# A change to a kernel

A Trainium2 kernel in raw Bass. Each change is traced through the code before it is run; then its result is given, and at the end why.

## The inputs

From the reference program:

~~~python
kernel_name = 'mk_xattn_ffn_d4_seqx_r4_a17d77'
~~~

The reference program's inputs, by name, type and shape:

~~~text
x: float32 [8, 256, 256]
ctx_1024: float32 [8, 77, 256]
fside_SxS2_0: float32 [256, 77]
L0_xattn_Wq: float32 [16, 256, 16]
L0_xattn_bq: float32 [16, 16]
L0_xattn_Wk: float32 [16, 256, 16]
L0_xattn_bk: float32 [16, 16]
L0_xattn_Wv: float32 [16, 256, 16]
L0_xattn_bv: float32 [16, 16]
L0_xattn_Wo: float32 [256, 256]
L0_xattn_bo: float32 [256]
L0_ffn_w1: float32 [1024, 256]
L0_ffn_conv_w: float32 [1024, 1, 3]
L0_ffn_conv_b: float32 [1024]
L0_ffn_w2: float32 [256, 1024]
L1_xattn_Wq: float32 [256, 256]
L1_xattn_Wk: float32 [256, 256]
L1_xattn_Wv: float32 [256, 256]
L1_xattn_Wp: float32 [256, 256]
L1_xattn_bp: float32 [256]
L1_xattn_ln_g: float32 [16]
L1_xattn_ln_b: float32 [16]
L1_ffn_in_proj_w: float32 [768, 256]
L1_ffn_in_proj_b: float32 [768]
L1_ffn_out_w: float32 [256, 256]
L1_ffn_out_b: float32 [256]
L1_ffn_gate_w: float32 [8, 256]
L1_ffn_gate_b: float32 [8]
L1_ffn_w1: float32 [8, 1024, 256]
L1_ffn_b1: float32 [8, 1024]
L1_ffn_w2: float32 [8, 256, 1024]
L1_ffn_b2: float32 [8, 256]
L1_ffn_ln1_g: float32 [256]
L1_ffn_ln1_b: float32 [256]
L1_ffn_ln2_g: float32 [256]
L1_ffn_ln2_b: float32 [256]
L2_xattn_Wq: float32 [256, 256]
L2_xattn_Wkv: float32 [256, 512]
L2_xattn_Wo: float32 [256, 256]
L2_xattn_rel_bias: float32 [32, 16]
L2_ffn_signatures_raw: float32 [64, 256]
L2_ffn_knot_values: float32 [8]
L2_ffn_temperature: float32 [1]
L2_ffn_compress_w1: float32 [256, 64]
L2_ffn_compress_b1: float32 [64]
L2_ffn_compress_w2: float32 [64, 2]
L2_ffn_compress_b2: float32 [2]
L2_ffn_spline_w1: float32 [64, 2, 16]
L2_ffn_spline_b1: float32 [64, 16]
L2_ffn_spline_w2: float32 [64, 16, 1]
L2_ffn_spline_b2: float32 [64, 1]
L2_ffn_directions: float32 [64, 256]
L2_ffn_norm_gamma: float32 [256]
L2_ffn_norm_beta: float32 [256]
L2_ffn_output_scale: float32 [1]
L3_ffn_weight: float32 [256, 256]
~~~

## The kernel

This version passes the check below. Parts that the changes do not touch are left out, as marked.

~~~python
import itertools
from contextlib import ExitStack
import numpy as np
import concourse.bass as bass
from concourse import mybir
F32 = mybir.dt.float32
BF16 = mybir.dt.bfloat16
U32 = mybir.dt.uint32
ALU = mybir.AluOpType
ACT = mybir.ActivationFunctionType
AX = mybir.AxisListType
P = 128
B = 8
S = 256
T = S // P
NT = B * T
D = 256
# ... lines 18 to 20 left out
DH = D // H
HC = H // C
HB = 4
FF = 1024
FC = FF // P
E = 8
G = 128
NTILES = 64
NCL = 8
TPC = NTILES // NCL
GRID = 16
COMP = 64
KNOTS = 8
BUCKETS = 32
NREL = S + S2 - 1
TABLE = 3 * GRID + GRID + 1 + D
# ... lines 37 to 43 stand in the diff
    out = (rel > 0).astype(np.int32) * half
    rel = np.abs(rel)
    far = np.log(np.maximum(rel, 1).astype(np.float32) / np.float32(exact)) / np.float32(np.log(128 / exact))
    far = exact + (far * np.float32(half - exact)).astype(np.int32)
    return out + np.where(rel < exact, rel, np.minimum(far, half - 1))
PACK0 = dict(ident=P, ones=P, blk=HC, iota=NTILES,
# ... lines 50 to 61 left out
class Chain:
    def __init__(self, eng, sem):
        self.eng, self.sem, self.base, self.reg, self.per, self.n = eng, sem, 0, None, 0, 0
    def begin(self, reg, per):
        self.reg, self.per, self.n = reg, per, 0
# ... lines 67 to 70 left out
    def inc(self, ins):
        ins.then_inc(self.sem, 1)
        self.n += 1
        if self.reg is None:
            self.base += 1
            self.n = 0
# ... lines 77 to 81 left out
    def link(self, ins):
        self.inc(ins)
        self.sync()
def program(nc, pack0, pack1, pack2, x_in, ctx_in, ctxT_in, w1T_in, w2T_in, ew1_in, ew2_in, out):
    with ExitStack() as ctx:
        def sb(name, shape, dt=F32):
            return ctx.enter_context(nc.sbuf_tensor(name, shape, dt))
        def sem(name):
            return ctx.enter_context(nc.semaphore(name))
        def sems(stage, *names):
            return {"stage": stage, **{n: sem(f"{stage}_{n}") for n in names}}
        X = sb("X", [P, NT, D])
# ... lines 94 to 98 left out
        big = sb("big", [P, 4 * NT * D])
# ... lines 100 to 102 left out
        PS = ctx.enter_context(nc.psum_tensor("PS", [P, 8, 512], F32))
        assert N2 + KEEP0 <= N0, (N2 + KEEP0, N0)
        w = {}
        for tensor, pack, at in ((W0, PACK0, 0), (W1, PACK1, 0), (W0, PACK2, KEEP0)):
# ... lines 107 to 109 left out
        ident, ones, blk, iota = w["ident"], w["ones"], w["blk"], w["iota"]
        def kc(name, n):
            return w[name].rearrange("p (c n) -> p c n", c=C)
        def bank(b, n=512, at=0, parts=P):
            return PS[0:parts, b, at:at + n]
        class Cut:
            def __init__(self, tensor, at=0, end=None):
                self.t, self.at, self.end = tensor, at, end
            def __call__(self, n, parts=P, dt=F32):
                words = n if dt != BF16 else n // 2
                v = self.t[0:parts, self.at:self.at + words]
                self.at += words
                assert self.end is None or self.at <= self.end, (self.at, self.end)
                assert self.at <= self.t.shape[1], self.at
                return v.bitcast(BF16) if dt == BF16 else v
# ... lines 125 to 150 left out
        def stage_end(eng, name):
            eng.drain().then_inc(stage_done, 1)
            eng.wait_ge(stage_done, 4 * stage_number[name])
        def stage_left(eng):
            eng.drain().then_inc(stage_done, 1)
# ... lines 156 to 170 left out
        CHUNKS = [min(P * c, HS - P) for c in range(NCH)]
# ... lines 172 to 175 left out
        for c in range(NCH):
            at, done = CHUNKS[c], (CHUNKS[c - 1] + P if c else 0)
# ... lines 178 to 184 left out
        F_END = 3 * C * FF + FC * (S + 2) + FC * 3 * P
# ... lines 186 to 197 left out
        F_END = C * FF + FC * D + (C * FF + FC * D) // 2 + FC * (S + 2) + FC * 3 * P
# ... lines 199 to 208 left out
        cut = Cut(big, C * FF + FC * D, F_END)
# ... lines 210 to 215 left out
        cut.at = C * FF + FC * D + (C * FF + FC * D) // 2 + FC * (S + 2)
# ... lines 217 to 237 left out
        at_ = sems("att", "w_centered", "k_psum", "v_psum", "v_kept", "vb_zero", "vb_done", "ring_full", "ring_free",
                   "var_ready", "rstd_ready", "z_ready", "s_full", "s_free", "max_ready", "sub_ready", "p_ready",
                   "o_full", "on_ready", "ot_full", "ot_ready", "y_full", "y_done",
                   "ksq_ready", "kvar_ready", "kr_ready", "kn_ready", "kb_ready", "qsq_ready", "qvar_ready", "qr_ready", "qn_ready", "xb_ready", "vb_done_too")
        AHEAD = {0: 2, 1: 3, 2: 2}
        KR_EARLY = 2
        def extras(lay, u):
            i, odd = divmod(u, 2)
            j = i + AHEAD[lay]
            if lay != 1:
                early = [("q" if odd else "z", j)] if j < B else []
                return early + ([("rs" if odd else "rz", i - 2)] if lay == 2 and i >= 2 else [])
            if not odd:
                return [("z", j)] if j < B else []
            first = [("kt", j - 1), ("qt", j - 1)] if j - 1 < B else []
            return first + ([("q", j)] if j < B else [])
# ... lines 254 to 265 left out
        ring = {}
# ... lines 267 to 320 left out
        def att_dve(v, ch, lay):
# ... lines 322 to 326 left out
            def scores(u):
# ... lines 328 to 386 left out
            def keys_kept():
                for n in range(4):
                    m, half = n // 2, n % 2
                    v.wait_ge(s["k_psum"], 4 * lay + n + 1)
                    for w2 in range(2):
                        dst = a_KB[lay][:, m, w2, 4 * half:4 * half + 4, :].rearrange("p b s -> p (b s)")
                        src = bank(n, 4 * S2)
# ... lines 394 to 433 left out
            for u in range(NT + 1):
# ... lines 435 to 456 left out
                    rows_summed(v, ch, i + 4)
                if lay == 2 and not odd and i + 3 < B:
# ... lines 459 to 464 stand in the diff
                    residual(u - 1)
                j = i + AHEAD[lay] + 1
# ... lines 467 to 469 left out
                    z_of(j)
                if lay == 2 and odd and i >= 1:
# ... lines 472 to 477 stand in the diff
            ch.link(v.tensor_reduce(a_kvar[:, n * 2 * H:(n + 1) * 2 * H],
                                    a_ksq[:, n * 2 * D:(n + 1) * 2 * D].rearrange("p (g d) -> p g d", d=DH), AX.X, ALU.add))
# ... lines 480 to 483 left out
        def vb_zeroed(g, lay):
            g.memset(a_VB[lay].rearrange("p c k b d -> p (c k b d)"), 0.0).then_inc(at_["vb_zero"], 1)
        def v_ones(g, lay):
            g.memset(a_V[lay][:, :, :, DH:DH + 1].rearrange("p h b d -> p (h b) d"), 1.0).then_inc(at_["vb_zero"], 1)
        def key_rstd(g, j):
            g.wait_ge(at_["kvar_ready"], j // 2 + 1)
            g.tensor_tensor(a_kr[:, j * H:(j + 1) * H], a_kvar[:, j * H:(j + 1) * H], neghalf[0:S2, 0:H],
                            ALU.pow).then_inc(at_["kr_ready"], 1)
# ... lines 492 to 502 left out
        def att_pool(g, lay):
# ... lines 504 to 507 left out
            def biased(j):
                bias = w["bo0" if lay == 0 else "bp1"].unsqueeze(1).broadcast_to([P, T, D])
                g.wait_ge(s["z_ready"], SAMPLE(lay, j) + 1)
                xs = X[:, T * j:T * j + T, :]
                g.tensor_tensor(xs, xs, bias, ALU.add).then_inc(s["xb_ready"], 1)
            def rstd_of(j):
                sample_rstd(g, lay, j)
            def row_rstd(k):
                g.wait_ge(route["var_ready"], k + 1)
                shifted_power(g, r_rstd[k % 2], r_shift[k % 2], r_ve[k % 2], r_mv[k % 2]).then_inc(route["rstd_ready"], 1)
            def row_based(k):
                g.wait_ge(route["z_kept"], k + 1)
                xs = X[:, T * k:T * k + T, :]
                g.tensor_tensor(xs, xs, w["nb"].unsqueeze(1).broadcast_to([P, T, D]), ALU.add)
            def subtracted(u):
                sc3 = a_sc[lay][u % 3].rearrange("p (h s) -> p h s", h=H)
                g.wait_ge(s["max_ready"], S_FREE(lay, u))
                g.tensor_tensor(sc3, sc3, a_mx[u % 3].unsqueeze(2).broadcast_to([P, H, S2]),
                                ALU.subtract).then_inc(s["sub_ready"], 1)
# ... lines 527 to 595 left out
        def extra_kept(a, lay, kind, j):
# ... lines 597 to 611 left out
            elif kind == "qt":
                a.activation(a_QT[lay][j % 2], bank(b).rearrange("p (c n) -> p c n", c=C), ACT.Identity,
                             bias=a_gq[:, 1:2], scale=a_gq[:, 0:1]).then_inc(s["ring_free"], 1)
# ... lines 615 to 626 left out
        def att_act(a, lay):
            s = at_
            scale = {0: DH ** -0.5, 1: 1.0, 2: 1.0}[lay]
            def taken(*key):
                a.wait_ge(s["ring_full"], ring[(lay,) + key] + 1)
            def extra(kind, j):
                extra_kept(a, lay, kind, j)
            def exps(u):
                a.wait_ge(s["sub_ready"], PTILE(lay, u) + 1)
                a.activation(a_sc[lay][u % 3], a_sc[lay][u % 3], ACT.Exp, scale=scale).then_inc(s["p_ready"], 1)
            def probs(u, g):
                taken("p", u, g)
                n = 4 if g < 2 else 2
                a.activation(a_PT[lay][u % 2][:, 4 * g:4 * g + n, :], bank(ring_bank(lay, "p", u, g), n * P).rearrange("p (c n) -> p c n", c=n),
                             ACT.Copy).then_inc(s["ring_free"], 1)
            def z_made(j):
                a.wait_ge(s["ring_full"], ring[(lay, "z", j - 2)] + 1)
                a.wait_ge(s["rstd_ready"], SAMPLE(lay, j) + 1)
                for t in range(T):
                    ins = a.activation(a_z[lay][j % 2][:, t, :], X[:, T * j + t, :], ACT.Identity,
                                       bias=a_shift[j % 2][:, t:t + 1], scale=a_rstd[j % 2][:, t:t + 1])
                ins.then_inc(s["z_ready"], 1)
            def row_normed(k):
                a.wait_ge(route["rstd_ready"], k + 1)
                for t in range(T):
                    ins = a.activation(r_Z[:, T * k + t, :], X[:, T * k + t, :], ACT.Identity,
                                       bias=r_shift[k % 2][:, t:t + 1], scale=r_rstd[k % 2][:, t:t + 1])
                ins.then_inc(route["z_kept"], 1)
            def outs(u):
                a.wait_ge(s["ot_full"], PTILE(lay, u) + 1)
                a.activation(a_OT[lay], bank(6 + u % 2, D).rearrange("p (c n) -> p c n", c=C), ACT.Copy).then_inc(s["ot_ready"], 1)
# ... lines 658 to 665 left out
            if lay == 0:
                a.wait_ge(s["v_psum"], 6)
                a.activation(w["bo0"], bank(7, D), ACT.Copy)
                a.activation(w["bp1"], bank(7, D, D), ACT.Copy).then_inc(s["w_centered"], 1)
            exps(0)
            if lay == 1:
                extra("kt", 1)
                extra("qt", 1)
                a.wait_ge(ffn0["o_psum"], B)
            for u in range(NT + 1):
# ... lines 676 to 680 left out
                if u < NT:
                    probs(u, 2)
# ... lines 683 to 688 stand in the diff
                    z_made(i + 3)
                if lay == 2 and not odd and i >= 2:
                    row_normed(i - 2)
                if u < NT:
# ... lines 693 to 703 stand in the diff
                    ins = pe.matmul(bank(b, D, r * D, S2), CTXT[:, k, 2 * n + r, :], wt[:, k, :], start=(k == 0), stop=(k == C - 1))
            return ins
        def keys_made(pe, lay, n, b):
            wk = kc(f"wk{lay}", D)
            m, half = n // 2, n % 2
# ... lines 709 to 715 left out
            ins.then_inc(at_["k_psum"], 1)
        def values_made(pe, lay, n, b):
            by_position(pe, kc(f"wv{lay}", D), b, n).then_inc(at_["v_psum"], 1)
        def ring_taken(pe, lay, *key):
            n = ring[(lay,) + key]
            if n >= 2:
                pe.wait_ge(at_["ring_free"], n - 1)
            return 4 + n % 2
        def extra_made(pe, lay, kind, j):
# ... lines 725 to 732 left out
            elif kind == "rz":
                pe.wait_ge(route["z_kept"], j + 1)
# ... lines 735 to 737 left out
            elif kind == "rs":
                pe.wait_ge(s["ring_free"], ring[(lay, "rz", j)] + 1)
# ... lines 740 to 767 left out
        def att_pe(pe, lay):
# ... lines 769 to 786 left out
            def extra(kind, j):
                extra_made(pe, lay, kind, j)
            def scores(u):
# ... lines 790 to 871 left out
            for u in range(NT + 1):
# ... lines 873 to 883 left out
                if lay == 0 and u == NT:
                    pe.wait_ge(s["s_free"], S_FREE(0, NT - 1))
                    pe.wait_ge(ffn0["wsum_ready"], 2)
                    pe.matmul(bank(0, 2), ones, f_tot, start=True, stop=True).then_inc(ffn0["wsum_psum"], 1)
                if u >= 1:
                    projected(u - 1)
                if u < NT:
                    outputs(u, 2).then_inc(s["o_full"], 1)
# ... lines 892 to 900 stand in the diff
        f_w1q = cut(C * FF, dt=BF16).rearrange("p (c n) -> p c n", c=C)
        f_w2q = cut(FC * D, dt=BF16).rearrange("p (c n) -> p c n", c=FC)
        f_G = cut(FC * (S + 2)).rearrange("p (f s) -> p f s", f=FC)
        cut = Cut(W1)
# ... lines 905 to 909 left out
        cut = Cut(scr)
# ... lines 911 to 930 left out
        ffn0 = sems("ffn0", "wsum_ready", "wsum_psum", "taps_ready", "w_ready", "wide1_ready", "zT_psum", "zT_ready", "h_psum", "g_ready", "y_psum", "silu_ready", "amax_ready", "amaxT_psum",
# ... lines 932 to 940 left out
        def weight_sum(v, n):
# ... lines 942 to 945 left out
            v.tensor_reduce(f_tot[:, n:n + 1], (f_w1, f_w2)[n], AX.X, ALU.add,
                            apply_absolute_value=True).then_inc(ffn0["wsum_ready"], 1)
        def weight_means(v, ch):
            v.wait_ge(ffn0["wsum_psum"], 1)
            ch.link(v.tensor_scalar(f_mean, bank(0, 2), 1.0 / (FF * D), 1e-5, ALU.mult, ALU.max))
            ch.link(v.reciprocal(f_inv, f_mean))
        def weight_rounded(v, n):
            src = (f_w1, f_w2)[n]
            v.tensor_scalar(src, src, f_inv[:, n:n + 1], ROUND, ALU.mult, ALU.add).then_inc(ffn0["wsum_ready"], 1)
        def weight_signs(a, n):
            a.wait_ge(ffn0["wsum_ready"], 3 + n)
            a.activation((f_w1q, f_w2q)[n].rearrange("p c n -> p (c n)"), (f_w1, f_w2)[n], ACT.Sign,
                         bias=f_round[:, 1:2]).then_inc(ffn0["w_ready"], 1)
# ... lines 959 to 1262 left out
        cut = Cut(big)
# ... lines 1264 to 1267 left out
        cut = Cut(scr, FF * C + FC * D)
# ... lines 1269 to 1274 left out
        two = lambda view: [view() for _ in range(2)]
        cut = Cut(scr)
# ... lines 1277 to 1300 left out
        SHARE = sb("SHARE", [P, NT, 2])
# ... lines 1302 to 1315 left out
        cut = Cut(scr, 8192)
# ... lines 1317 to 1320 left out
        cut = Cut(scr, work_end[2] + KB_WORDS + V_WORDS)
# ... lines 1322 to 1327 left out
        qkv = sems("qkv", "var_ready", "rstd_ready", "z_ready", "zT_psum", "zT_ready", "qkv_psum", "q_evac", "v_evac", "z_kept", "bias_psum", "bias_ready")
        samp = sems("samp", "row8_ready", "eb2_psum", "eb2_kept", "v_loaded", "prod_ready", "b_dve", "b_pe", "sub_ready", "exp_ready",
                    "vprod_ready", "d_psum", "cT_ready", "y_full", "y_taken", "var_ready", "rstd_ready", "x1_ready", "xT_psum", "xT_ready",
                    "top_ready", "texp_ready", "sel_ready", "slot_ready")
        rows_zeroed, rows_moved = sem("rows_zeroed"), sem("rows_moved")
        moe = sems("moe", "xT_psum", "xT_ready", "h_psum", "h_act", "h_dve", "y_psum", "y_dve", "y_sent")
# ... lines 1334 to 1337 left out
        def clocked(pe, b, n, at=0):
            size = 512 - at
            for _ in range(n):
                pe.matmul(bank(b, size, at), identb[:, :], identb[:, :].unsqueeze(1).broadcast_to([P, size // P, P]), start=True, stop=True)
        def tiles(i, t=0, n=1):
# ... lines 1343 to 1874 left out
        def moe_dve(v, ch):
# ... lines 1876 to 1878 left out
            def ordered():
                at = SLOT[:, :].rearrange("p (n k) -> p k n", k=2)
                part = SHARE[:, :, :].rearrange("p n k -> p k n")
# ... lines 1882 to 1943 left out
        def lower_added(g, half):
            b = slice(half * B // 2, (half + 1) * B // 2)
            samples = lambda m: m.rearrange("p (b t) d -> p b t d", t=T)[:, b, :, :]
# ... lines 1947 to 1994 left out
        def last_sent(eng):
            stores = eng.value_load(GROUPS[0:1, 3 * E:3 * E + 1], min_val=1, max_val=MAX_GROUPS)
            eng.wait_ge(last_stored, 16 * stores + 16)
            eng.sem_inc(moe["y_sent"], 1)
        VALUE_BANKS = (6, 7, 5, 6)
        def norm2_act(a):
# ... lines 2001 to 2003 left out
            for n in range(4):
                m, half = n // 2, n % 2
                a.wait_ge(at_["k_psum"], 8 + n + 1)
# ... lines 2007 to 2009 left out
                ins.then_inc(at_["kb_ready"], 1)
        def norm2_pe(pe):
            pe.wait_ge(in_w2, 32)
            for n in range(4):
                if n == 3:
                    pe.wait_ge(at_["v_kept"], 8 + 1)
                values_made(pe, 2, n, VALUE_BANKS[n])
            for n in range(4):
# ... lines 2018 to 2024 stand in the diff
        r_pick = cut(NT * NTILES)
        r_comp = cut(NT * 2).rearrange("p (n j) -> p n j", n=NT)
        r_ohc, r_ohl, r_eq, r_sel = (cut(NT * NCL).rearrange("p (n c) -> p n c", n=NT) for _ in range(4))
        r_m = cut(NT)
        r_ix = cut(NT)
        cut = Cut(W1, P, P + PACK1["in_w"] + PACK1["in_b"] + PACK1["out_w"])
        r_SC = cut(NT * NS).rearrange("p (n k) -> p n k", n=NT)
# ... lines 2032 to 2040 left out
        r_h = sb("r_h", [COMP, B * S])[:, :]
        r_temp = csmall(1)
        g_unread = csmall(1)
# ... lines 2044 to 2050 stand in the diff
            raw = w["sig"][0:NTILES, :]
            ch.inc(v.tensor_scalar(r_q, raw, 0.3, None, ALU.is_gt))
            ch.link(v.tensor_scalar(r_ql, raw, -0.3, None, ALU.is_lt))
            v.tensor_tensor(r_q, r_q, r_ql, ALU.subtract).then_inc(s["sig_ready"], 1)
            v.wait_ge(s["sig_psum"], 1)
            sig_ps = bank(4, C * NTILES)
            ch.link(v.tensor_reduce(r_cs, sig_ps.rearrange("p (c n l) -> p c n l", c=C, n=NCL), AX.X, ALU.add))
            ch.inc(v.tensor_copy(r_sigT[:, :, NCL:NS], sig_ps.rearrange("p (c n) -> p c n", c=C)))
            ch.link(v.tensor_scalar(r_sigT[:, :, 0:NCL], r_cs, 0.0, None, ALU.is_gt))
            ch.link(v.tensor_scalar(r_cs, r_cs, 0.0, None, ALU.is_lt))
            v.tensor_tensor(r_sigT[:, :, 0:NCL], r_sigT[:, :, 0:NCL], r_cs, ALU.subtract).then_inc(s["sigT_ready"], 1)
        def signatures_pe(pe):
            s = route
            pe.wait_ge(s["sig_ready"], 1)
# ... lines 2065 to 2140 stand in the diff
        b_oT, b_osT = (cut(B * P).rearrange("p (i n) -> p i n", i=B) for _ in range(2))
        b_y = cut(T * D).rearrange("p (t d) -> p t d", t=T)
        b_ln = {}
        for kind in "scf":
# ... lines 2145 to 2155 left out
        cut = Cut(W1, P + PACK1["in_w"] + PACK1["in_b"] + PACK1["out_w"])
# ... lines 2157 to 2168 left out
        tail = sems("tail", "var_ready", "rstd_ready", "cz_ready", "fz_ready", "par_psum", "o_psum", "o_ready",
# ... lines 2170 to 2192 left out
        def last_weights_dve(v, ch, part):
# ... lines 2194 to 2207 left out
            v.tensor_copy(h_wide, h_wsc.unsqueeze(2).broadcast_to([P, C, P])).then_inc(tail["w_ready"], 1)
        def last_weights_pe(pe):
            pe.wait_ge(tail["w_ready"], 1)
            for o in range(C):
                for c in range(C):
                    pe.transpose(bank(0).bitcast(BF16)[:, c * D + o * P:c * D + (o + 1) * P],
                                 h_wb[:, o, c * P:(c + 1) * P], identb[:, :])
                ins = pe.transpose(bank(1, P, o * P), h_wide[:, o, :], ident)
            ins.then_inc(qkv["bias_psum"], 1)
        def last_weights_act(a):
            a.wait_ge(qkv["bias_psum"], 2)
            a.activation(h_w3T, bank(0).bitcast(BF16)[:, 0:C * D].rearrange("p (c n) -> p c n", c=C), ACT.Copy)
# ... lines 2220 to 2246 stand in the diff
                    ch.inc(v.bn_stats(stats[:, t, :], src(t)))
                ch.sync()
                for t in range(T):
                    ins = v.bn_aggr(mv_[:, t, :], stats[:, t, :])
                    if kind != "s":
                        ch.inc(ins)
# ... lines 2253 to 2256 left out
            def curve(i):
                mv_ = b_ln["s"][1]
                v.wait_ge(*at("y_psum", i + 1))
                if i:
                    v.wait_ge(*at("x1_ready", i))
                stats_of("s", lambda t: bank(i % 2, D, t * D))
                v.wait_ge(s["var_ready"], b_var["s", i])
                for t in range(T):
                    ins = v.scalar_tensor_tensor(out=b_y[:, t, :], in0=bank(i % 2, D, t * D), scalar=mv_[:, t, 0:1], in1=w["ng"],
                                                 op0=ALU.subtract, op1=ALU.mult)
                ins.then_inc(s["y_used"], 1)
# ... lines 2268 to 2280 left out
            def rotated(i):
# ... lines 2282 to 2284 left out
                v.reciprocal(h_inv, h_sc[i % 2]).then_inc(s["am_ready"], 1)
            def ternary(i):
                v.wait_ge(s["y3_psum"], i + 1)
                if i >= 2:
                    v.wait_ge(s["x_ready"], i - 1)
                for t in range(T):
# ... lines 2291 to 2297 stand in the diff
                    curve_added(j)
                if 1 <= j <= B:
                    mixed(j - 1)
                if j + 1 < B:
                    curve(j + 1)
# ... lines 2303 to 2331 left out
        def tail_act(a):
            s = tail
            def normed(kind, i, z, src):
# ... lines 2335 to 2338 left out
                for t in range(T):
                    ins = a.activation(z[:, t, :], src(t), ACT.Identity, bias=nmr_[:, t:t + 1], scale=rstd_[:, t:t + 1])
                ins.then_inc(s[kind + "z_ready"], 1)
            def turned(kind, i):
# ... lines 2343 to 2352 stand in the diff
                if 1 <= j <= B:
                    normed("f", j - 1, f3_z, lambda t: bank(4, D, t * D))
                if j < B:
                    turned("c", j)
                if 1 <= j <= B:
                    turned("f", j - 1)
                    a.activation(rows(j - 1), bank(4).rearrange("p (t d) -> p t d", t=T), ACT.Copy).then_inc(s["x2_ready"], 1)
                if j < B:
                    a.wait_ge(s["h_psum"], j + 1)
                    a.activation(c_aT, bank(3, S, 0, S2), ACT.Gelu_apprx_tanh).then_inc(s["h_ready"], 1)
                if 0 <= j - 2 < B:
# ... lines 2364 to 2369 left out
                    a.activation(h_qb, h_q, ACT.Identity, bias=h_round[:, 1:2]).then_inc(s["q_ready"], 1)
                    a.wait_ge(s["qT_psum"], i + 1)
                    a.activation(h_qT, bank(3, S, S).bitcast(BF16).rearrange("p (c s) -> p c s", c=C),
                                 ACT.Copy).then_inc(s["qT_ready"], 1)
        def tail_pe(pe):
# ... lines 2375 to 2381 stand in the diff
                    pe.wait_ge(*at("y_used", i - 1))
                for t in range(T):
                    lanes = slice(t * NTILES, (t + 1) * NTILES)
                    pe.matmul(bank(i % 2, D, t * D), ident, r_Z[:, T * i + t, :], start=True, stop=False)
                    if t:
                        pe.wait_ge(*at("half_psum", i + 1))
                    ins = pe.matmul(bank(i % 2, D, t * D), b_osT[lanes, i, :], w["table"][lanes, NPAR:TABLE], start=False, stop=True)
                    if t == 0:
                        ins.then_inc(s["half_psum"], 1)
                ins.then_inc(s["y_psum"], 1)
            def turn(kind, i):
# ... lines 2393 to 2395 left out
                    pe.wait_ge(*at(kind + "_ready", i))
                for t in range(T):
# ... lines 2398 to 2421 stand in the diff
                if 1 <= j <= B:
                    turn("f", j - 1)
                if j < B:
# ... lines 2425 to 2431 left out
                    for t in range(T):
                        pe.matmul(bank(4, D, t * D), ident, X[:, T * j + t, :], start=True, stop=False)
                        if t == 0:
                            pe.wait_ge(s["h_ready"], j + 1)
# ... lines 2436 to 2465 left out
        def out_sp(sp):
            for i in range(B):
                sp.wait_ge(tail["x_ready"], i + 1)
# ... lines 2469 to 2497 left out
        def _(g):
# ... lines 2499 to 2508 left out
            stage_end(g, "att1")
            qkv_pool(g)
            stage_end(g, "qkv")
            samp_pool(g)
            stage_end(g, "samp")
            moe_pool(g)
# ... lines 2515 to 2523 stand in the diff
            a.wait_ge(in_ctx, 16)
            a.wait_ge(in_w0, 16)
            att_act(a, 0)
            stage_end(a, "att0")
            ffn0_act(a)
            stage_left(a)
            att_act(a, 1)
            stage_end(a, "att1")
            qkv_act(a)
            stage_end(a, "qkv")
            samp_act(a)
            stage_end(a, "samp")
            moe_act(a)
# ... lines 2537 to 2545 stand in the diff
            pe.wait_ge(in_ctx, 16)
            pe.wait_ge(in_w0, 16)
            att_pe(pe, 0)
            stage_end(pe, "att0")
            ffn0_pe(pe)
            stage_left(pe)
# ... lines 2552 to 2554 left out
            stage_end(pe, "qkv")
            samp_pe(pe)
            stage_end(pe, "samp")
            moe_pe(pe)
            stage_end(pe, "moe")
# ... lines 2560 to 2568 stand in the diff
            ch = Chain(v, dve_chain)
            v.wait_ge(in_w0, 16)
            v.wait_ge(in_x, 16)
            ch.inc(v.tensor_copy(identb[:, :], ident))
            att_dve(v, ch, 0)
            stage_end(v, "att0")
# ... lines 2575 to 2577 left out
            stage_end(v, "att1")
            qkv_dve(v, ch)
            stage_end(v, "qkv")
            samp_dve(v, ch)
            stage_end(v, "samp")
            moe_dve(v, ch)
# ... lines 2584 to 2592 stand in the diff
def _row(a):
    a = a.reshape(1, -1)
# ... lines 2595 to 2611 left out
def kernel(**inputs):
# ... lines 2613 to 2618 left out
    parts0 = dict(
        ident=np.eye(P, dtype=np.float32), ones=np.ones((P, P), np.float32),
        blk=(np.arange(P)[:, None] // DH == np.arange(HC)[None, :]).astype(np.float32),
        iota=_all(np.arange(NTILES, dtype=np.float32)),
# ... lines 2623 to 2630 left out
    parts1 = dict(
        before=np.triu(np.ones((P, P), np.float32), 1),
# ... lines 2633 to 2638 left out
        onehot=_pad((relative_bucket(rel)[None, :] == np.arange(BUCKETS)[:, None]).astype(np.float32)),
# ... lines 2640 to 2643 left out
    parts2 = dict(
# ... lines 2645 to 2647 left out
        oscale=_all(a["L2_ffn_output_scale"]), cw1=_rows(a["L2_ffn_compress_w1"]),
        cb1=_pad(a["L2_ffn_compress_b1"][:, None]), cw2=_pad(a["L2_ffn_compress_w2"]), cb2=_all(a["L2_ffn_compress_b2"]),
        table=np.concatenate([spline, spline], 0), ng=_all(a["L2_ffn_norm_gamma"]), nb=_all(a["L2_ffn_norm_beta"]),
# ... lines 2651 to 2658 left out
    args, sent = [], {}
    for name, array in arrays.items():
        sent[name] = np.ascontiguousarray(array)
        args.append(nc.dram_tensor(name, array.shape, F32, kind="ExternalInput").ap())
    args.append(nc.dram_tensor("out", (B, S, D), F32, kind="ExternalOutput").ap())
# ... lines 2664 to 2666 left out
~~~

## The check

Each version is built for the chip and then run in the instruction-level simulator with its race detector on. The run must end, and the outputs must be finite and agree with the reference within bounds. A version can fail by a data race, a semaphore race, a deadlock, NaN or inf, wrong values, a read of memory that it has not written, or a refusal by the build. The simulator fills memory that was never written with NaN and refuses most reads of bytes that still belong to an earlier tile.

## Change 1, to the kernel above

~~~diff
--- before.py
+++ after.py
@@ -37,7 +37,7 @@
 EPS = 1e-5
 ROUND = 1.5 * 2.0 ** 23
 NORMS = ("ffn0", "norm2", "spline", "ctx3", "ffn3")
-STAGES = ("att0", "ffn0", "att1", "qkv", "samp", "moe", "att2", "gates", "tail")
+STAGES = ("att0", "ffn0", "att1", "qkv", "samp", "moe", "att2", "tail")
 def relative_bucket(rel):
     half = BUCKETS // 2
     exact = half // 2
@@ -459,6 +459,21 @@
                     rows_added(v, ch, i + 3)
                 if lay == 2 and u in (9, 10, 11):
                     last_weights_dve(v, ch, u - 9)
+                if lay == 2 and u == 12:
+                    gate_constants(v, ch)
+                    gate_scores_kept(v, 3)
+                    gate_args(v, *PARTS[0], r_SC[:, :, 0:NCL])
+                if lay == 2 and u == 13:
+                    calibrated(v, ch, *PARTS[0], 0)
+                if lay == 2 and u == 14:
+                    first_max(v, ch, *PARTS[0], r_ohc)
+                    cluster_picked(v, ch, *PARTS[0])
+                    gate_args(v, *PARTS[0], r_sel)
+                if lay == 2 and u == 15:
+                    calibrated(v, ch, *PARTS[0], 1)
+                    first_max(v, ch, *PARTS[0], r_ohl)
+                if lay == 2 and u == NT:
+                    tile_onehot(v, *PARTS[0])
                 if u + 2 < NT:
                     scores(u + 2)
                 if u >= 1:
@@ -472,6 +487,8 @@
                     row_stats(i - 1)
             if lay == 2:
                 row_stats(B - 1)
+                late_gates(v, ch, 1)
+                late_gates(v, ch, 2)
         def key_vars(v, ch, n):
             s = at_
             v.wait_ge(s["ksq_ready"], n + 1)
@@ -683,6 +700,10 @@
                 if u + 1 < NT:
                     exps(u + 1)
                 i, odd = divmod(u, 2)
+                if lay == 2 and u in (12, 14):
+                    gate_exp(a, (u - 12) // 2)
+                if lay == 2 and u == NT - 1:
+                    compressed_act(a, 0, EARLY)
                 if lay == 2 and u == 0:
                     z_made(2)
                 if lay == 2 and odd and i + 3 < B:
@@ -693,11 +714,20 @@
                     for kind, j in extras(lay, u):
                         extra(kind, j)
             if lay == 2:
-                for u in range(NT, NT + 4):
-                    if u == NT + 2:
-                        row_normed(B - 1)
-                    for kind, j in extras(lay, u):
-                        extra(kind, j)
+                extra("rz", B - 2)
+                gate_exp(a, 2)
+                row_normed(B - 1)
+                extra("rs", B - 2)
+                extra("rz", B - 1)
+                gate_exp(a, 3)
+                extra("rs", B - 1)
+                last_weights_act(a)
+                onehots_kept(a, 0)
+                gate_exp(a, 4)
+                compressed_act(a, EARLY, NT)
+                gate_exp(a, 5)
+                a.wait_ge(route["cp_ready"], 1)
+                a.activation(r_comp, r_comp, ACT.Tanh).then_inc(gates["tanh_ready"], 1)
         def by_position(pe, wt, b, n):
             for r in range(2):
                 for k in range(C):
@@ -892,9 +922,24 @@
                     for kind, j in extras(lay, u):
                         extra(kind, j)
             if lay == 2:
-                for u in range(NT, NT + 4):
-                    for kind, j in extras(lay, u):
-                        extra(kind, j)
+                extra("rz", B - 2)
+                extra("rs", B - 2)
+                last_weights_pe(pe)
+                clocked(pe, 3, 2)
+                extra("rz", B - 1)
+                clocked(pe, 3, 4)
+                extra("rs", B - 1)
+                pe.wait_ge(gates["onehot_ready"], 1)
+                onehots_turned(pe, range(0, 4), True)
+                compressed_pe(pe, 0, EARLY, 1)
+                pe.wait_ge(s["ring_free"], ring[2, "rs", B - 1] + 1)
+                parameters(pe, 0)
+                clocked(pe, 3, 6)
+                compressed_pe(pe, EARLY, NT, 2)
+                pe.wait_ge(gates["onehot_ready"], 2)
+                onehots_turned(pe, range(4, 6), False)
+                pe.wait_ge(gates["arg_ready"], 6)
+                clocked(pe, 0, 18)
         cut = Cut(big)
         f_w1 = cut(C * FF)
         f_w2 = cut(FC * D)
@@ -2018,7 +2063,7 @@
                 keys_made(pe, 2, n, n)
         NS = NCL + NTILES
         r_Z = big[:, 3 * NT * D:4 * NT * D].rearrange("p (n d) -> p n d", n=NT)
-        cut = Cut(big, 0, F_END)
+        cut = Cut(big, NT * D, 2 * NT * D)
         g_v, g_val = (cut(NT * NCL) for _ in range(2))
         g_in = cut(NT * NCL * (KNOTS - 1)).rearrange("p (n k) -> p n k", k=KNOTS - 1)
         r_OH = cut(NT * NTILES).rearrange("p (n c l) -> p n c l", n=NT, c=NCL)
@@ -2044,7 +2089,10 @@
         r_dk = csmall(KNOTS)
         route = sems("route", "sig_ready", "sig_psum", "sigT_ready", "var_ready", "rstd_ready", "z_kept",
                      "h_ready", "comp_psum", "cp_ready")
-        gates = sems("gates", "arg_ready", "exp_ready")
+        gates = sems("gates", "arg_ready", "exp_ready", "onehot_ready", "tanh_ready")
+        PARTS = ((0, 8), (8, 12), (12, 16))
+        EARLY = 10
+        COMP_AT = 300
         def signatures_dve(v, ch):
             s = route
             v.wait_ge(in_w2, 32)
@@ -2065,76 +2113,101 @@
             for c in range(C):
                 ins = pe.transpose(bank(4, NTILES, c * NTILES), r_q[:, c * P:(c + 1) * P], ident[0:NTILES, 0:NTILES])
             ins.then_inc(s["sig_psum"], 1)
-        def compressed_act(a):
+        def compressed_act(a, n0, n1):
+            h = r_h[:, n0 * P:n1 * P]
+            a.activation(h, h, ACT.Gelu, bias=w["cb1"][0:COMP, :]).then_inc(route["h_ready"], 1)
+            a.activation(g_unread, ident[:, 0:1], ACT.Exp)
+        def compressed_pe(pe, n0, n1, part):
             s = route
-            a.activation(r_h, r_h, ACT.Gelu, bias=w["cb1"][0:COMP, :]).then_inc(s["h_ready"], 1)
-        def compressed_pe(pe):
-            s = route
-            pe.wait_ge(s["h_ready"], 1)
-            for n in range(NT):
-                ins = pe.matmul(bank(3, 2, 2 * (n % T * B + n // T)), r_h[:, n * P:(n + 1) * P], w["cw2"][0:COMP, :], start=True, stop=True)
+            pe.wait_ge(s["h_ready"], part)
+            for n in range(n0, n1):
+                ins = pe.matmul(bank(6, 2, COMP_AT + 2 * (n % T * B + n // T)), r_h[:, n * P:(n + 1) * P], w["cw2"][0:COMP, :],
+                                start=True, stop=True)
             ins.then_inc(s["comp_psum"], 1)
         def compressed_dve(v):
             s = route
-            v.wait_ge(s["comp_psum"], 1)
+            v.wait_ge(s["comp_psum"], 2)
             cb2 = w["cb2"].unsqueeze(1).broadcast_to([P, NT, 2])
-            v.tensor_tensor(r_comp, bank(3, NT * 2).rearrange("p (n j) -> p n j", n=NT), cb2, ALU.add).then_inc(s["cp_ready"], 1)
-        def gates_dve(v, ch):
-            s = gates
+            v.tensor_tensor(r_comp, bank(6, NT * 2, COMP_AT).rearrange("p (n j) -> p n j", n=NT), cb2, ALU.add).then_inc(s["cp_ready"], 1)
+        def gate_constants(v, ch):
             ch.link(v.tensor_scalar(r_temp, w["temp"], 1e-6, None, ALU.add))
-            ch.link(v.reciprocal(r_temp, r_temp))
+            ch.inc(v.reciprocal(r_temp, r_temp))
             ch.link(v.tensor_tensor(r_dk[:, 0:KNOTS - 1], w["knots"][:, 1:KNOTS], w["knots"][:, 0:KNOTS - 1], ALU.subtract))
-            io = iota[:, 0:NCL].unsqueeze(1).broadcast_to([P, NT, NCL])
-            segment = [P, NT * NCL, KNOTS - 1]
+        def gate_args(v, n0, n1, scores):
+            args = g_v[:, n0 * NCL:n1 * NCL].rearrange("p (n c) -> p n c", c=NCL)
+            v.tensor_scalar(args, scores[:, n0:n1, :], r_temp, -87.0, ALU.mult, ALU.max).then_inc(gates["arg_ready"], 1)
+        def gate_exp(a, turn):
+            n0, n1 = PARTS[turn // 2]
+            args = g_v[:, n0 * NCL:n1 * NCL]
+            a.wait_ge(gates["arg_ready"], turn + 1)
+            a.activation(args, args, ACT.Exp, scale=-1.0).then_inc(gates["exp_ready"], 1)
+        def calibrated(v, ch, n0, n1, turn):
+            at = slice(n0 * NCL, n1 * NCL)
+            segment = [P, (n1 - n0) * NCL, KNOTS - 1]
             steps = iota[:, 0:KNOTS - 1].unsqueeze(1).broadcast_to(segment)
-            def calibrated(scores, turn):
-                args = g_v.rearrange("p (n c) -> p n c", n=NT)
-                v.tensor_scalar(args, scores, r_temp, -87.0, ALU.mult, ALU.max).then_inc(s["arg_ready"], 1)
-                v.wait_ge(s["exp_ready"], turn + 1)
-                ch.link(v.tensor_scalar(g_v, g_v, 1.0, None, ALU.add))
-                ch.link(v.reciprocal(g_v, g_v))
-                ch.link(v.tensor_scalar(g_v, g_v, float(KNOTS - 1), None, ALU.mult))
-                ch.link(v.tensor_tensor(g_in, g_v.unsqueeze(2).broadcast_to(segment), steps, ALU.subtract))
-                ch.link(v.tensor_scalar(g_in, g_in, 0.0, 1.0, ALU.max, ALU.min))
-                ch.link(v.tensor_tensor(g_in, g_in, r_dk[:, 0:KNOTS - 1].unsqueeze(1).broadcast_to(segment), ALU.mult))
-                ch.link(v.tensor_reduce(g_val, g_in, AX.X, ALU.add))
-                ch.link(v.tensor_scalar(g_val, g_val, w["knots"][:, 0:1], None, ALU.add))
-                return g_val.rearrange("p (n c) -> p n c", n=NT)
-            def first_max(src, onehot):
-                ch.link(v.tensor_reduce(r_m, src, AX.X, ALU.max))
-                ch.link(v.tensor_tensor(r_eq, src, r_m.unsqueeze(2).broadcast_to([P, NT, NCL]), ALU.is_equal))
-                ch.link(v.tensor_scalar(r_eq, r_eq, -float(NCL), float(NCL), ALU.mult, ALU.add))
-                ch.link(v.tensor_tensor(r_eq, r_eq, io, ALU.add))
-                ch.link(v.tensor_reduce(r_ix, r_eq, AX.X, ALU.min))
-                ch.link(v.tensor_tensor(onehot, io, r_ix.unsqueeze(2).broadcast_to([P, NT, NCL]), ALU.is_equal))
-            v.wait_ge(at_["ring_free"], ring[2, "rs", B - 1] + 1)
-            first_max(calibrated(r_SC[:, :, 0:NCL], 0), r_ohc)
-            pick = r_pick.rearrange("p (n c l) -> p n c l", n=NT, c=NCL)
-            ch.link(v.tensor_tensor(pick, r_SC[:, :, NCL:NS].rearrange("p n (c l) -> p n c l", c=NCL),
-                                    r_ohc.unsqueeze(3).broadcast_to([P, NT, NCL, TPC]), ALU.mult))
-            ch.link(v.tensor_reduce(r_sel, pick.rearrange("p n c l -> p n l c"), AX.X, ALU.add))
-            compressed_dve(v)
-            first_max(calibrated(r_sel, 1), r_ohl)
-            ch.link(v.tensor_tensor(r_OH, r_ohc.unsqueeze(3).broadcast_to([P, NT, NCL, TPC]),
-                                    r_ohl.unsqueeze(2).broadcast_to([P, NT, NCL, TPC]), ALU.mult))
-        def gates_pool(g):
-            pass
-        def gates_act(a):
-            s = gates
-            for turn in range(2):
-                a.wait_ge(s["arg_ready"], turn + 1)
-                a.activation(g_v, g_v, ACT.Exp, scale=-1.0).then_inc(s["exp_ready"], 1)
-                if turn == 0:
-                    compressed_act(a)
-                    a.activation(g_unread, ident[:, 0:1], ACT.Exp)
-                    last_weights_act(a)
-            a.wait_ge(route["cp_ready"], 1)
-            a.activation(r_comp, r_comp, ACT.Tanh)
-        def gates_pe(pe):
-            compressed_pe(pe)
-            last_weights_pe(pe)
-            pe.wait_ge(gates["arg_ready"], 2)
-            clocked(pe, 2, 36)
+            g, gi, gv = g_v[:, at], g_in[:, at, :], g_val[:, at]
+            v.wait_ge(gates["exp_ready"], turn + 1)
+            ch.link(v.tensor_scalar(g, g, 1.0, None, ALU.add))
+            ch.link(v.reciprocal(g, g))
+            ch.link(v.tensor_scalar(g, g, float(KNOTS - 1), None, ALU.mult))
+            ch.link(v.tensor_tensor(gi, g.unsqueeze(2).broadcast_to(segment), steps, ALU.subtract))
+            ch.link(v.tensor_scalar(gi, gi, 0.0, 1.0, ALU.max, ALU.min))
+            ch.link(v.tensor_tensor(gi, gi, r_dk[:, 0:KNOTS - 1].unsqueeze(1).broadcast_to(segment), ALU.mult))
+            ch.link(v.tensor_reduce(gv, gi, AX.X, ALU.add))
+            ch.link(v.tensor_scalar(gv, gv, w["knots"][:, 0:1], None, ALU.add))
+        def first_max(v, ch, n0, n1, onehot):
+            size = [P, n1 - n0, NCL]
+            io = iota[:, 0:NCL].unsqueeze(1).broadcast_to(size)
+            src = g_val[:, n0 * NCL:n1 * NCL].rearrange("p (n c) -> p n c", c=NCL)
+            m, ix, eq = r_m[:, n0:n1], r_ix[:, n0:n1], r_eq[:, n0:n1, :]
+            ch.link(v.tensor_reduce(m, src, AX.X, ALU.max))
+            ch.link(v.tensor_tensor(eq, src, m.unsqueeze(2).broadcast_to(size), ALU.is_equal))
+            ch.link(v.tensor_scalar(eq, eq, -float(NCL), float(NCL), ALU.mult, ALU.add))
+            ch.link(v.tensor_tensor(eq, eq, io, ALU.add))
+            ch.link(v.tensor_reduce(ix, eq, AX.X, ALU.min))
+            ch.link(v.tensor_tensor(onehot[:, n0:n1, :], io, ix.unsqueeze(2).broadcast_to(size), ALU.is_equal))
+        def cluster_picked(v, ch, n0, n1):
+            n = n1 - n0
+            pick = r_pick[:, n0 * NTILES:n1 * NTILES].rearrange("p (n c l) -> p n c l", n=n, c=NCL)
+            ch.link(v.tensor_tensor(pick, r_SC[:, n0:n1, NCL:NS].rearrange("p n (c l) -> p n c l", c=NCL),
+                                    r_ohc[:, n0:n1, :].unsqueeze(3).broadcast_to([P, n, NCL, TPC]), ALU.mult))
+            ch.link(v.tensor_reduce(r_sel[:, n0:n1, :], pick.rearrange("p n c l -> p n l c"), AX.X, ALU.add))
+        def tile_onehot(v, n0, n1):
+            size = [P, n1 - n0, NCL, TPC]
+            v.tensor_tensor(r_OH[:, n0:n1, :, :], r_ohc[:, n0:n1, :].unsqueeze(3).broadcast_to(size),
+                            r_ohl[:, n0:n1, :].unsqueeze(2).broadcast_to(size), ALU.mult).then_inc(gates["onehot_ready"], 1)
+        def gate_scores_kept(v, j):
+            v.wait_ge(at_["ring_free"], ring[2, "rs", j] + 1)
+        def late_gates(v, ch, part):
+            n0, n1 = PARTS[part]
+            gate_scores_kept(v, n1 // T - 1)
+            gate_args(v, n0, n1, r_SC[:, :, 0:NCL])
+            calibrated(v, ch, n0, n1, 2 * part)
+            first_max(v, ch, n0, n1, r_ohc)
+            cluster_picked(v, ch, n0, n1)
+            gate_args(v, n0, n1, r_sel)
+            if part == 2:
+                compressed_dve(v)
+            calibrated(v, ch, n0, n1, 2 * part + 1)
+            first_max(v, ch, n0, n1, r_ohl)
+            tile_onehot(v, n0, n1)
+        def onehots_turned(pe, samples, done):
+            for i in samples:
+                ins = pe.transpose(bank(2 + i // 4, P, (i % 4) * P), r_OH[:, T * i:T * i + T, :, :].rearrange("p n c l -> p (n c l)"), ident)
+            if done:
+                ins.then_inc(tail["o_psum"], 1)
+        def onehots_kept(a, n):
+            a.wait_ge(tail["o_psum"], n + 1)
+            a.activation((b_oT if n < 2 else b_osT)[:, 4 * (n % 2):4 * (n % 2) + 4, :],
+                         bank(2 + n % 2).rearrange("p (i n) -> p i n", i=4), ACT.Copy).then_inc(tail["o_ready"], 1)
+        def parameters(pe, half):
+            pe.wait_ge(tail["o_ready"], half + 1)
+            for n in range(half * NT // 2, (half + 1) * NT // 2):
+                lanes = slice((n % T) * NTILES, (n % T + 1) * NTILES)
+                ins = pe.matmul(bank(4 + 2 * (n % T) + n // 8, NPAR, (n // T % 4) * NPAR), b_oT[lanes, n // T, :], w["table"][lanes, 0:NPAR],
+                                start=True, stop=True)
+            ins.then_inc(tail["par_psum"], 1)
+        NPAR = 4 * GRID + 1
         cut = Cut(scr)
         b_hh, b_h2 = (cut(NT * GRID).rearrange("p (n g) -> p n g", n=NT) for _ in range(2))
         b_mag = cut(NT)
@@ -2220,27 +2293,25 @@
             a.activation(h_row, bank(1, D), ACT.Copy).then_inc(tail["wT_ready"], 1)
         def tail_dve(v, ch):
             s = tail
-            def magnitudes():
-                par = PS[:, 4:8, 0:4 * (4 * GRID + 1)].rearrange("p b (t k) -> p b t k", t=4)
-                by_bank = lambda m: m.rearrange("p (b t) g -> p b t g", b=4)
-                wide = [P, 4, 4, GRID]
-                comp, hh, h2 = by_bank(r_comp), by_bank(b_hh), by_bank(b_h2)
-                mag = b_mag.rearrange("p (b t) -> p b t", b=4)
-                v.wait_ge(s["par_psum"], 1)
+            def magnitudes(half):
+                par = PS[:, 4 + half:8:T, 0:4 * NPAR].rearrange("p b (t k) -> p b t k", t=4)
+                tiles_of = lambda m: m.rearrange("p (b h t) g -> p b h t g", b=T, h=2)[:, :, half, :, :]
+                wide = [P, T, 4, GRID]
+                comp, hh, h2 = tiles_of(r_comp), tiles_of(b_hh), tiles_of(b_h2)
+                mag = b_mag.rearrange("p (b h t) -> p b h t", b=T, h=2)[:, :, half, :]
+                v.wait_ge(s["par_psum"], half + 1)
                 ch.inc(v.tensor_tensor(hh, par[:, :, :, 0:GRID], comp[:, :, :, 0:1].broadcast_to(wide), ALU.mult))
                 ch.link(v.tensor_tensor(h2, par[:, :, :, GRID:2 * GRID], comp[:, :, :, 1:2].broadcast_to(wide), ALU.mult))
-                ch.link(v.tensor_tensor(b_hh, b_hh, b_h2, ALU.add))
+                ch.link(v.tensor_tensor(hh, hh, h2, ALU.add))
                 ch.link(v.tensor_tensor(hh, par[:, :, :, 2 * GRID:3 * GRID], hh, ALU.add))
-                ch.link(v.tensor_scalar(b_hh, b_hh, 0.0, None, ALU.max))
+                ch.link(v.tensor_scalar(hh, hh, 0.0, None, ALU.max))
                 ch.link(v.tensor_tensor(hh, par[:, :, :, 3 * GRID:4 * GRID], hh, ALU.mult))
-                ch.link(v.tensor_reduce(b_mag, b_hh, AX.X, ALU.add))
+                ch.link(v.tensor_reduce(mag, hh, AX.X, ALU.add))
                 ch.link(v.tensor_tensor(mag, par[:, :, :, 4 * GRID], mag, ALU.add))
-                ch.link(v.tensor_scalar(b_mag, b_mag, w["oscale"], None, ALU.mult))
-                flat = r_OH.rearrange("p (i t) c l -> p i t (c l)", t=T)
-                for n in range(2):
-                    half = flat[:, 4 * n:4 * n + 4, :, :]
-                    size = b_mag.rearrange("p (t i) -> p i t", t=T)[:, 4 * n:4 * n + 4, :]
-                    v.tensor_tensor(half, half, size.unsqueeze(3).broadcast_to([P, 4, T, NTILES]), ALU.mult).then_inc(s["os_ready"], 1)
+                ch.link(v.tensor_scalar(mag, mag, w["oscale"], None, ALU.mult))
+                onehot = r_OH.rearrange("p (i t) c l -> p i t (c l)", t=T)[:, 4 * half:4 * half + 4, :, :]
+                size = b_mag.rearrange("p (t i) -> p i t", t=T)[:, 4 * half:4 * half + 4, :]
+                v.tensor_tensor(onehot, onehot, size.unsqueeze(3).broadcast_to([P, 4, T, NTILES]), ALU.mult).then_inc(s["os_ready"], 1)
             def stats_of(kind, src):
                 stats, mv_, ve_, rstd_, nm_, nmr_ = b_ln[kind]
                 for t in range(T):
@@ -2291,7 +2362,9 @@
                     ins = v.scalar_tensor_tensor(out=h_y[i % 2][:, t, :], in0=bank(7, D, t * D), scalar=h_sc[i % 2][:, t:t + 1],
                                                  in1=h_row, op0=ALU.mult, op1=ALU.mult)
                 ins.then_inc(s["y3_used"], 1)
-            magnitudes()
+            v.wait_ge(gates["tanh_ready"], 1)
+            magnitudes(0)
+            magnitudes(1)
             curve(0)
             for j in range(B + 3):
                 if j < B:
@@ -2343,10 +2416,8 @@
                 a.wait_ge(*at(kind + "_psum", i + 1))
                 a.activation(c_zT if kind == "c" else f3_zT, bank(2 if kind == "c" else 6).rearrange("p (c n) -> p c n", c=C),
                              ACT.Copy).then_inc(s[kind + "_ready"], 1)
-            for n in range(4):
-                a.wait_ge(s["o_psum"], n + 1)
-                a.activation((b_oT if n < 2 else b_osT)[:, 4 * (n % 2):4 * (n % 2) + 4, :],
-                             bank(2 + n % 2).rearrange("p (i n) -> p i n", i=4), ACT.Copy).then_inc(s["o_ready"], 1)
+            for n in range(1, 4):
+                onehots_kept(a, n)
             for j in range(B + 2):
                 if j < B:
                     normed("c", j, c_z, lambda t: X[:, T * j + t, :])
@@ -2375,7 +2446,6 @@
             pe.wait_ge(in_ctx, 32)
             s = tail
             had = kc("had", D)
-            NPAR = 4 * GRID + 1
             def curve(i):
                 pe.wait_ge(s["o_ready"], 3 + i // 4)
                 if i >= 2:
@@ -2398,24 +2468,15 @@
                     for c in range(C):
                         ins = pe.transpose(bank(2 if kind == "c" else 6, P, c * S + t * P), z[:, t, c * P:(c + 1) * P], ident)
                 ins.then_inc(s[kind + "_psum"], 1)
-            def onehots(n):
-                for i in range(4 * n, 4 * n + 4):
-                    ins = pe.transpose(bank(2 + n, P, (i % 4) * P), r_OH[:, T * i:T * i + T, :, :].rearrange("p n c l -> p (n c l)"), ident)
-                ins.then_inc(s["o_psum"], 1)
-            onehots(0)
-            onehots(1)
-            for n in range(NT):
-                if n % 8 == 0:
-                    pe.wait_ge(s["o_ready"], n // 8 + 1)
-                lanes = slice((n % T) * NTILES, (n % T + 1) * NTILES)
-                ins = pe.matmul(bank(4 + 2 * (n % T) + n // 8, NPAR, (n // T % 4) * NPAR), b_oT[lanes, n // T, :], w["table"][lanes, 0:NPAR],
-                                start=True, stop=True)
-            ins.then_inc(s["par_psum"], 1)
+            pe.wait_ge(gates["onehot_ready"], 3)
+            onehots_turned(pe, range(6, 8), True)
+            parameters(pe, 1)
             for n in range(2):
                 pe.wait_ge(*at("os_ready", n + 1))
-                onehots(n)
-            curve(0)
-            curve(1)
+                onehots_turned(pe, range(4 * n, 4 * n + 4), True)
+                if n == 0:
+                    curve(0)
+                    curve(1)
             for j in range(B + 2):
                 if j < B:
                     turn("c", j)
@@ -2515,9 +2576,7 @@
             stage_end(g, "moe")
             last_sent(g)
             att_pool(g, 2)
-            stage_end(g, "att2")
-            gates_pool(g)
-            stage_end(g, "gates")
+            stage_left(g)
             tail_pool(g)
         @block.scalar
         def _(a):
@@ -2537,9 +2596,7 @@
             stage_end(a, "moe")
             norm2_act(a)
             att_act(a, 2)
-            stage_end(a, "att2")
-            gates_act(a)
-            stage_end(a, "gates")
+            stage_left(a)
             tail_act(a)
         @block.tensor
         def _(pe):
@@ -2560,9 +2617,7 @@
             signatures_pe(pe)
             norm2_pe(pe)
             att_pe(pe, 2)
-            stage_end(pe, "att2")
-            gates_pe(pe)
-            stage_end(pe, "gates")
+            stage_left(pe)
             tail_pe(pe)
         @block.vector
         def _(v):
@@ -2584,9 +2639,7 @@
             stage_end(v, "moe")
             signatures_dve(v, ch)
             att_dve(v, ch, 2)
-            stage_end(v, "att2")
-            gates_dve(v, ch)
-            stage_end(v, "gates")
+            stage_left(v)
             tail_dve(v, ch)
 def _rows(a):
     return a.reshape(-1, P, a.shape[1]).transpose(1, 0, 2).reshape(P, -1)
~~~

### Trace

1. The hunks, in order.
- `STAGES` loses "gates".
- DVE att2 gains gate work at u = 12..16 and `late_gates` 1 and 2.
- ACT and PE att2 tails are spelled out, with gate, weight and one-hot work between and after the extras. Banks 0, 1, 2, 3, 4 and 6 are touched.
- The gate cut moves to `Cut(big, NT * D, 2 * NT * D)`.
- `gates` gains `onehot_ready` and `tanh_ready`; `PARTS`, `EARLY` and `COMP_AT` are new, and `NPAR` moves out of `tail_pe`.
- The gate functions are split by tile range, and the compression result moves from bank 3 to bank 6.
- `magnitudes` is split by half, and the tail loops are adapted.
- The att2 and gates barriers become one `stage_left` per compute engine.

2. Space: NT = 16, D = 256, so the cut is words 4096..8192. g_v and g_val take 256, g_in 16*8*7 = 896, r_OH 1024, r_pick 1024, r_comp 32, four 128-word tiles 512, r_m and r_ix 32. The sum is 3776, below 4096. r_Z starts at 12288. The first gate write is at u = 12; `rows_added(v, ch, i + 3)` reaches sample 7 at i = 4, so the printed additions of sample rows end before it. What each big word held before is in unprinted lines.

3. Do the extras keep their order? The old u = 16..19 gave rz6, rs6, rz7, rs7. The new lists on both engines give rz6, rs6, rz7, rs7. `row_normed(6)` stays at u = 16, and `row_normed(B - 1)` precedes rz7 on ACT. Ring numbers are kept.

4. Can DVE stall inside the loop? At u = 12 it waits for rs 3. `extras(2, 11)` has i = 5 and yields rs 3. ACT at u = 11 also needs `exps(12)`, whose scores DVE handled at u = 10. ACT at u = 12 meets `exps(13)` before `gate_exp(0)`; scores(13) came at u = 11. DVE at u = 13 then finds exp_ready 1. The same pattern serves `gate_exp(1)` at u = 14 and exp_ready 2 at u = 15. No cycle shows.

5. The end of att2, by counts.
- DVE: `late_gates(1)` waits for rs 5 (kept at u = 15), sends arg 3, waits exp 3, sends arg 4, waits exp 4, sends onehot_ready 2. `late_gates(2)` waits for rs 7, sends arg 5, waits exp 5, sends arg 6, waits comp_psum 2, waits exp 6, sends onehot_ready 3.
- ACT: exp 3 needs arg 3; row_normed(7) needs DVE's earlier `row_stats(B - 1)`; exp 4 precedes rs 7 and needs only arg 4. Then come weights, o_psum 1, exp 5, h_ready 2, exp 6, cp_ready and tanh.
- PE: weights, rz7, rs7, onehot_ready 1, o_psum 1, h_ready 1, comp_psum 1, o_ready 1, par_psum 1, h_ready 2, comp_psum 2, onehot_ready 2, arg 6.
Each wait is met by an increment that does not depend on it. The cycle suspicion closes.

6. Tail counts: PE waits onehot_ready 3 and gives o_psum 2; ACT `onehots_kept(1)` gives o_ready 2; `parameters(pe, 1)` gives par_psum 2. The scaled halves give o_psum 3 and 4, and ACT's n = 2, 3 wait for exactly those. `curve(0)` and `curve(1)` need o_ready 3, reachable before the second half is turned. DVE enters `curve(0)` only after both halves of `magnitudes`, and the second needs no scaled transposes.

7. PSUM, bank 6. `COMP_AT` puts compression at columns 300..331; `parameters` uses 4*65 = 260 columns. Does `parameters(pe, 0)` destroy part 1? Each compression matmul is start and stop alone; the Trainium skill's PSUM page says first_mm clears bits, not data. The data stays. After comp_psum 2 PE goes to banks 3, 0, 3, then 5 and 7, so DVE's read of bank 6 is not met by a PE write. "turn f" into bank 6 comes later than both magnitudes.

8. Bank 6 before that: OT reads use `bank(6 + u % 2, D)`; tile 15 uses bank 7 and tile 14's users precede onehot_ready 1 at DVE's u = 16. Bank 7 is written again after onehot_ready 3, beyond residual(15). The bank of `projected` is not printed. Since it runs between parts of the outputs(u) group, it cannot share O's bank without the group's bits being cleared, which fits banks 6 and 7.

9. Bank 4: `parameters(pe, 0)` waits ring_free for rs 7, so ACT has read both ring banks. Banks 0 and 1: PE writes weights after it has consumed tile 15's probabilities, which come after the score reads. `clocked(pe, 0, 18)` waits arg 6, which follows exp 5, which follows `last_weights_act` in ACT's strict FIFO. Bank 3: clocks precede one-hots 4..7, read only by `onehots_kept(1)` after o_psum 2.

10. With the barrier gone, is b_oT in low scr written too early? `onehots_kept(0)` runs after PE finished att2's matmuls and after row_normed(7), hence after `row_stats(7)` and residual(15), and after the Pool power. DVE's b_hh writes wait for tanh_ready, later still.

11. Pool's `row_based` adds nb to X without an increment. Before, the barrier ordered it. Now `stage_left(g)` drains, and the tail's rstd comes from Pool afterwards. `curve_added` on DVE would need that rstd for its scale; its own wait is in left-out lines, but nothing reads X in the tail before it in printed code.

12. In-place hazards. r_OH is scaled for samples 0..3 after par_psum 1, behind the transposes 0..3; samples 4..7 after par_psum 2. r_h columns 0..1279 are samples 0..4; rs 4 falls at u = 13, and Gelu at u = 15. Part 2 follows exp 5, whose argument waited for rs 7.

13. Index check. r_comp slot is (n % T)*8 + n // T, viewed as (b h t), so sample = 4h + t. Its bank is 4 + 2b + h, which the slice `4 + half:8:T` gives. NPAR = 65 matches. PARTS (0,8), (8,12), (12,16) match samples 0..3, 4..5, 6..7. `io`, `steps` and the r_dk shapes follow the range. Chained links close DVE reads, and `gate_constants` incs the reciprocal before the link that covers both.

14. No fault follows from the printed lines. The riskiest new access is DVE's update of X in the tail after Pool's unsignalled `row_based`; the drain in `stage_left(g)` ahead of Pool's rstd work orders it. The second is the reuse of big words 4096..8192 at u = 12. The forecast is a pass, with doubt on the left-out layout lines.

Verdict before the run: it passes the check (chance of passing: 76 in 100).

### Result

The version failed with a data race.

~~~text
PsumBankConflict: PSUM bank conflict (core 0): PE WRITE(PS) and the earlier PE WRITE(PS) both use PSUM bank 6, partitions 0-31, and nothing orders them: the earlier instruction is PE instruction #4168 and engine PE is only synchronized with PE instructions through #4158. PSUM collision: two Tensor Engine matmuls from different row tiles (stationary operands at SBUF partitions 0 and 64, tiling mode 64x128) write the same PSUM bank quadrant (partitions 0-127 and 0-127) without ordering. The PE array runs different row tiles of one tiling mode concurrently; on trn2 this is NRT error 1004 (PSUM_COLLISION) at 4 or more fp32 columns per matmul and silently wrong sums at 1-2 columns.
Prior Instruction I-8772 :  PE Matmult out=[dt.float32@PS_set+3396:[[4096, 128], [1, 2]]] in=[dt.float32@W0_set+2771:[[5384, 64], [1, 2]], dt.float32@r_h_set+1152:[[2048, 64], [1, 128]]] start_tensor_calc=True stop_tensor_calc=True tile_size=(64, 128) tile_position=(0, 0)  update:S[route_comp_psum]++1
Current Instruction I-8776 :  PE Matmult out=[dt.float32@PS_set+3072:[[4096, 128], [1, 65]]] in=[dt.float32@W0_set+347351:[[5384, 64], [1, 65]], dt.float32@scr_set+786960:[[12288, 64], [1, 128]]] start_tensor_calc=True stop_tensor_calc=True tile_size=(64, 128) tile_position=(64, 0) 
~~~

## Trying a fix

The message sets two TensorE writes to bank 6 against each other. The prior one, at 3396 = 6*512 + 324, is `compressed_pe` for n = 9: 300 + 2*(8 + 4), from `r_h` partitions 0..63. The current one, at 3072, is `parameters(pe, 0)` for n = 1, with lanes 64..127. Different row tiles may run together, and `parameters` waits for nothing past the compression. The change's move from bank 3 to `bank(6, 2, COMP_AT + ...)`, interleaved with `parameters`, set it off; step 7 checked bits and data only. PE must await completion: `comp_psum` 1 before `parameters(pe, 0)`. The slip recurs in reverse when part 2 follows the odd parameter tiles, so it awaits `par_psum` 1. Bank 4 would share row tile 0, but there part 1 would precede the ring's `ring_free` wait.

~~~diff
--- before.py
+++ after.py
@@ -934,6 +934,8 @@
                 compressed_pe(pe, 0, EARLY, 1)
                 pe.wait_ge(s["ring_free"], ring[2, "rs", B - 1] + 1)
+                pe.wait_ge(route["comp_psum"], 1)
                 parameters(pe, 0)
                 clocked(pe, 3, 6)
+                pe.wait_ge(tail["par_psum"], 1)
                 compressed_pe(pe, EARLY, NT, 2)
                 pe.wait_ge(gates["onehot_ready"], 2)
~~~

Each wait counts an increment on the last matmul of the group just issued, so both row-tile switches in bank 6 become ordered. PE waits only for its own earlier work, which adds no cycle. The second `comp_psum` and `par_psum` increments follow the waits in PE order, so neither count races. `parameters(pe, 1)` uses banks 5 and 7 and needs no further wait. The remaining risk is a later fault in the tail, whose barriers the change removed. Chance of passing: 70 in 100.

The patched version passed the check.

The run confirms that the fault lay in bank 6; the patched version was not run on a chip. The patch cures it by completion waits. The `par_psum` wait was not tested alone, so the run does not show that it was needed. Its group is not "the group just issued": `clocked(pe, 3, 6)` stands between. Step 7 weighed DVE's read too, not "bits and data only". Bank 4, with the `ring_free` wait moved ahead, may be another place.

## Why change 1 failed

Two TensorE writes from different row tiles of one tiling mode may not be in one bank and quadrant without ordering, as the message and the Trainium skill's PSUM page state; queue order is not enough. Before the change, compression had bank 3, and each parameter bank held a single row tile: 4 and 5 from partition 0, 6 and 7 from 64. The page measured such collisions on trn2, so a chip is exposed; whether these two overlap there was not run.

The trace in hindsight. Step 7 is the wrong one. It found the shared bank, compared "columns 300..331" with "260 columns", and closed that question with "The data stays". Between the two PE writes it asked about `has_written` bits and overlap of columns, and never noted the operands' start partitions.

Step 14's "No fault follows from the printed lines" and its forecast of a pass fall with step 7. Step 11's remark that nothing in the printed tail reads X before `curve_added` is not settled by the printed lines: `normed("c", j, c_z, lambda t: X[...])` reads X on ACT, and part of its body is left out. The patched version passed without a change there.

To carry over. When small-K matmuls write one PSUM bank and quadrant, list each writer's stationary start partition and find what orders the writers whose row tiles of one tiling mode differ, such as a completion wait; disjoint columns are not enough.
